# A change to a kernel

A Trainium2 kernel in raw Bass. Each change is traced through the code before it is run; then its result is given, and at the end why.

## The inputs

From the reference program:

~~~python
kernel_name = 'mk_conv_seq_d4_conv_nchw512_r2_6983b7'
~~~

The reference program's inputs, by name, type and shape:

~~~text
x: float32 [8, 256, 32, 32]
L0_conv_w_proj: float32 [256, 768]
L0_conv_b_proj: float32 [768]
L0_conv_w_out: float32 [256, 256]
L0_conv_b_out: float32 [256]
L1_conv_gn_w: float32 [256]
L1_conv_gn_b: float32 [256]
L1_conv_wq: float32 [256, 256]
L1_conv_bq: float32 [256]
L1_conv_wk: float32 [256, 256]
L1_conv_bk: float32 [256]
L1_conv_wv: float32 [256, 256]
L1_conv_bv: float32 [256]
L1_conv_wo: float32 [256, 256]
L1_conv_bo: float32 [256]
L2_conv_f_w: float32 [256, 256]
L2_conv_f_b: float32 [256]
L2_conv_g_w: float32 [256, 256]
L2_conv_g_b: float32 [256]
L2_conv_h_w: float32 [256, 256]
L2_conv_h_b: float32 [256]
L2_conv_o_w: float32 [256, 256]
L2_conv_o_b: float32 [256]
L3_conv_w_qk: float32 [256, 256]
L3_conv_b_qk: float32 [256]
L3_conv_w_v: float32 [256, 256]
L3_conv_b_v: float32 [256]
L3_conv_mix_weight: float32 [2, 32]
L3_conv_w_out: float32 [256, 256]
L3_conv_bn_weight: float32 [256]
L3_conv_bn_bias: float32 [256]
~~~

## The kernel

This version passes the check below. Parts that the changes do not touch are left out, as marked.

~~~python
from contextlib import ExitStack
import concourse.bass as bass
from concourse import mybir
F32 = mybir.dt.float32
F32R = mybir.dt.float32r
ALU = mybir.AluOpType
ACT = mybir.ActivationFunctionType
X = mybir.AxisListType.X
P = 128
B = 8
C = 256
N = 1024
CT = C // P
NT = N // P
HALF = N // 2
HEADS = 8
D = C // HEADS
G = P // D
NG = HEADS // G
IMAX = 96
NMAX = 2 * NT
K0 = IMAX + NMAX
HT = NT // 2
# ... lines 24 to 30 stand in the diff
POOLED = 16
N2 = POOLED * POOLED
def adder(g, half, jt, pair):
    if jt == 0 or jt >= SUMMED:
        return None
    if (g, half) == UNITS[-1]:
        return "pool" if pair == 0 and jt % 2 == 0 else "vector"
    return "pool" if pair == 0 or jt in POOL_BOTH else "vector"
def next_unit(g, half):
    k = UNITS.index((g, half)) + 1
    return UNITS[k] if k < len(UNITS) else None
# ... lines 42 to 48 left out
def tensor_steps():
# ... lines 50 to 52 left out
        s += [("s0", *rows_of(UNITS[0], k))]
    s += [("m0", 0, 0)]
    for u in UNITS:
        for jt in range(NT):
            for pair in range(2):
                s += [("st0", *u, jt, pair)]
                s += [("s0", *rows_of(next_unit(*u), 2 * jt + pair))] if next_unit(*u) else []
# ... lines 60 to 66 stand in the diff
        s += [("qk", layer, t, ct) for t in range(2) for ct in range(CT)]
        s += [("v", 1, 0)] if layer == 1 else []
        s += [("s", layer, it) for it in range(4)] + [("v", layer, 1)] + [("s", layer, it) for it in range(4, NT)]
        s += [("m", layer), ("st", layer, 0), ("st", layer, 1)]
        for n in range(2, NT):
            s += [("st", layer, n), ("pv", layer, n - 2)]
            s += [("den", layer, 0)] if n == 5 else []
        s += [("pv", layer, NT - 2)]
        s += [("den", layer, 1), ("pv", layer, NT - 1)]
    s += [("kt", 0), ("kt", 1), ("qv",), ("mt",), ("g",), ("smt", 0), ("smt", 1), ("z", 0), ("z", 1)]
# ... lines 77 to 86 left out
    for layer in (1, 2):
# ... lines 88 to 100 left out
def vector_steps():
# ... lines 102 to 104 left out
    for u in UNITS:
        last, following = last_unit(*u), next_unit(*u)
        for jt in range(NT):
# ... lines 108 to 112 left out
            s += [("res_lo", *last)] if last and jt == 3 else []
            s += [("x1", 0, ct) for ct in range(CT)] if u == UNITS[-1] and jt == 5 else []
        if following:
            s += [(n, *following) for n in ("neg_hi", "neg_copy", "neg_lo")]
            s += [("max_rows", *following, h) for h in range(G)]
    s += [("stat", 1, 0, ct) for ct in range(CT)]
    s += [(n, *UNITS[-1]) for n in ("rec0", "rows0", "res", "res_lo")]
    s += [("x1", 1, ct) for ct in range(CT)] + [("stat", 1, 1, ct) for ct in range(CT)]
    for layer in (1, 2):
# ... lines 122 to 132 stand in the diff
        s += [("neg_hi", layer), ("neg_copy", layer), ("neg_lo", layer), ("max_in", layer)]
        for n in range(NT - 1):
            s += [("rec", layer, 0)] if n == 5 else []
            s += [("out", layer, 0), ("x", layer, 0, 0), ("x", layer, 0, 1)] if n == 6 else []
            s += [("exp_lo", layer, n)] + ([("add", layer, n)] if n % 4 else [])
        s += [("stat", layer + 1, 0, ct) for ct in range(CT)] + [("feat_lo", layer + 1, 0, ct) for ct in range(CT)]
        s += [("add", layer, NT - 1), ("exp_lo", layer, NT - 1)]
# ... lines 140 to 147 stand in the diff
    s += [("g_lo", 0), ("g_lo", 1), ("smt_lo", 0), ("smt_lo", 1), ("x_lo", 0), ("x_lo", 1)]
    s += [("z_stat", ct, k) for ct in range(CT) for k in range(2)]
    return s
def pool_steps():
    s = [("add0", *u, jt, pair) for u in UNITS for jt in range(NT) for pair in range(2)
         if adder(*u, jt, pair) == "pool"]
# ... lines 154 to 165 left out
    def one(self, *name):
        assert self.todo.pop(0) == name, name
        return 1
def last_reader(name):
    kind, rest = name[0], name[1:]
    return {
        "qk0": ("vector", "qk0_lo", *rest), "v0": ("scalar", "v0_kept", *rest),
        "s0": ("vector", "max0", *rest), "m0": ("vector", "max_rows", *rest, G - 1),
        "st0": ("scalar", "exp0", *rest), "den0": ("vector", "rec0", *rest),
        "ex0": ("vector", "res", *rest), "out0": ("vector", "x1", *rest, CT - 1),
# ... lines 176 to 182 stand in the diff
                    L1_wk, L1_bk, L1_wv, L1_bv, L1_wo, L1_bo, L2_f_w, L2_f_b, L2_g_w, L2_g_b, L2_h_w,
                    L2_h_b, L2_o_w, L2_o_b, L3_w_qk, L3_b_qk, L3_w_v, L3_b_v, L3_mix, L3_w_out,
                    L3_bn_w, L3_bn_b, out):
    tensor, scalar, vector, gps = (Steps(f()) for f in (tensor_steps, scalar_steps, vector_steps, pool_steps))
    tiles = [n for n in tensor.names if not n[0].startswith("pv")]
    place = {n: k for k, n in enumerate(tiles)}
# ... lines 189 to 202 left out
    with ExitStack() as ctx:
        def sb(name, shape, dt=F32):
            return ctx.enter_context(nc.sbuf_tensor(name, shape, dt))
# ... lines 206 to 218 left out
        wo0h = sb("wo0h", [P, CT, C], F32R)
        wo0l = sb("wo0l", [P, CT, C], F32R)
        wqk = {(l, t, s): sb(f"w_{l}{t}{s}", [P, CT, C], F32R) for l in (1, 2) for t in "qkv" for s in "hl"}
        w3h = sb("w3h", [P, CT, C], F32R)
        w3l = sb("w3l", [P, CT, C], F32R)
        ident = sb("ident", [P, P])
        ones = sb("ones", [P, P])
        ones_r = sb("ones_r", [P, P], F32R)
        gn_avg = sb("gn_avg", [P, P])
        gn_rest = sb("gn_rest", [P, P])
        heads_mask = sb("heads_mask", [P, P])
        mix_own = sb("mix_own", [P, P])
        mix_other = sb("mix_other", [P, P])
        mixcol = sb("mixcol", [P, 2])
        mask8 = sb("mask8", [NMAX, NT])
# ... lines 234 to 239 stand in the diff
        max_in = sb("max_in", [P, N], F32R)
        bn_rows = sb("bn_rows", [P, CT, 2 * B, 6])
        raw = sb("raw", [P, N])
        rec0 = sb("rec0", [P, P])
        act = sb("act", [P, CT, N])
        shared = share([("x_in", [P, CT, N], F32)], [("v0", [P, NT, C], F32)])
# ... lines 246 to 248 left out
        shared = share([("side_front", [P, 3 * N + HALF], F32), ("rows0", [P, HT, P], F32)],
                       [("side", [P, 2, CT, N], F32R)])
        side, rows0 = shared["side"], shared["rows0"]
# ... lines 252 to 264 left out
        vh, vl, ph, pl, p12, tmp, acc = (shared[n] for n in ("vh", "vl", "ph", "pl", "p12", "tmp", "acc"))
        kt, zbuf, qv, xp, row_sum, mtm, gh, gl, w3f, wo3 = (
# ... lines 267 to 272 left out
        def col(name, ct=None):
# ... lines 274 to 278 left out
        mv = small[:, 120:124].rearrange("p (t s) -> p t s", t=CT)
# ... lines 280 to 283 left out
        kbar, larger, mix_sum, mix_rec, mix_pi = (pairs[:, 22 + 2 * k:24 + 2 * k] for k in range(5))
# ... lines 285 to 287 left out
        weights_in = sem("weights_in"); vectors_in = sem("vectors_in"); consts_made = sem("consts_made")
        setup_tensor = sem("setup_tensor"); setup_scalar = sem("setup_scalar"); setup_vector = sem("setup_vector")
        tensor_done = sem("tensor_done"); scalar_done = sem("scalar_done")
        vector_done = sem("vector_done"); pool_done = sem("pool_done")
# ... lines 292 to 298 left out
        NVEC = 3 * G + 14 + G + 2
# ... lines 300 to 303 left out
        def _(sp):
# ... lines 305 to 312 left out
            for s, name in enumerate(("bq0", "bk0", "bv0")):
                for h in range(G):
                    sp.dma_start(col(name)[D * h:D * h + D, :], hb[s, h]).then_inc(vectors_in, 16)
            for name, v in (("bo0", L0_b_out), ("gnw", L1_gn_w), ("gnb", L1_gn_b), ("bq1", L1_bq),
                            ("bk1", L1_bk), ("bv1", L1_bv), ("bo1", L1_bo), ("bq2", L2_f_b), ("bk2", L2_g_b),
                            ("bv2", L2_h_b), ("bo2", L2_o_b), ("b3", L3_b_qk), ("bnw", L3_bn_w), ("bnb", L3_bn_b)):
                sp.dma_start(col(name), v.rearrange("(t p) -> p t", p=P)).then_inc(vectors_in, 16)
            for h in range(G):
                sp.dma_start(mixcol[D * h:D * h + D, :], L3_mix.rearrange("m d -> d m")).then_inc(vectors_in, 16)
# ... lines 322 to 341 left out
                sp.wait_ge(tensor_done, tensor.at(b, "pv0", *UNITS[-1], NT - 1))
# ... lines 343 to 369 left out
        def _(pool):
# ... lines 371 to 397 left out
            with pool.Fori(0, B) as b:
                gps.start()
                for u in UNITS:
                    for jt in range(1, SUMMED):
                        for pair in range(2):
# ... lines 403 to 405 left out
                            if u[0] == 1 and jt == 1:
                                pool.wait_ge(tensor_done, tensor.at(b, "den0", 0, u[1]))
# ... lines 408 to 437 left out
        def _(act_e):
            sc = nc.scalar
            ID = ACT.Identity
            def tile_wait(b, *name):
                act_e.wait_ge(tensor_done, tensor.at(b, *name))
                return tile[slot(*name)][:]
            act_e.wait_ge(weights_in, 16 * 13)
            w0 = stage[:, 0:3 * U].rearrange("p (t h s d) -> p t s h d", t=CT, h=HEADS, s=3)
            for ct in range(CT):
                for s in range(3):
                    sc.activation(w0h[:, ct, s, :].rearrange("p (h d) -> p h d", h=HEADS), w0[:, ct, s], ID
                                  ).then_inc(setup_scalar, 1)
            sc.activation(wo0h[:].rearrange("p t n -> p (t n)"), stage[:, 3 * U:4 * U], ID).then_inc(setup_scalar, 1)
            act_e.wait_ge(consts_made, 16)
            sc.activation(ones_r[:], ones[:], ID).then_inc(setup_scalar, 1)
            sc.activation(max_in[:], raw[:], ID).then_inc(setup_scalar, 1)
            flat = lambda w: w[:].rearrange("p t n -> p (t n)")
            for k, dst in enumerate((flat(wqk[1, "q", "h"]), flat(wqk[1, "k", "h"]), acc0[:, 0, 0, 0:U],
                                     flat(wqk[2, "q", "h"]), flat(wqk[2, "k", "h"]), acc0[:, 0, 1, 0:U],
                                     flat(w3h), None, flat(wo3))):
                act_e.wait_ge(setup_tensor, k + 1)
                src = tile[k % SLOTS][:, 0:U]
                src3 = src.rearrange("p (t n) -> p t n", t=CT)
                if k == 7:
                    sc.activation(w3f[:, :, C:], src3, ID).then_inc(setup_scalar, 1)
                else:
                    sc.activation(dst, src, ID).then_inc(setup_scalar, 1)
                if k == 6:
                    sc.activation(w3f[:, :, 0:C], src3, ID).then_inc(setup_scalar, 1)
# ... lines 467 to 472 stand in the diff
                sc.activation(xh[:, ct, :], x_in[:, ct, :], ID).then_inc(setup_scalar, 1)
            sc.activation(pairs[:, 46:47], ones[:, 0:1], ID).then_inc(scalar_done, scalar.count)
            with act_e.Fori(0, B) as b:
                scalar.start()
                def qk0_hi(t, g):
                    sc.activation(qk_r[:, t, 0, g, :], tile_wait(b, "qk0", t, g), ID, bias=col(("bq0", "bk0")[t], g)
                                  ).then_inc(scalar_done, scalar.one("qk0_hi", t, g))
                for g in range(NG):
                    for t in range(2):
                        if g == 0 and t == 1:
                            act_e.wait_ge(z_stored, 16 * b)
                            act_e.wait_ge(x3_stored, 16 * b)
                            act_e.wait_ge(pool_done, gps.before(b, "pool", 6, CT - 1))
                        qk0_hi(t, g)
                act_e.wait_ge(vector_done, vector.before(b, "x_lo", 1))
                for k in range(2):
                    sc.activation(v0[:, 4 * k:4 * k + 4, :].rearrange("p t n -> p (t n)"), tile_wait(b, "v0", k), ID
                                  ).then_inc(scalar_done, scalar.one("v0_kept", k))
                def summed(u, jt, pair):
                    if jt >= SUMMED:
                        act_e.wait_ge(tensor_done, tensor.at(b, "den0", *u))
                    elif adder(*u, max(jt, 1), pair) == "pool":
                        act_e.wait_ge(pool_done, gps.at(b, "add0", *u, max(jt, 1), pair))
                    else:
                        act_e.wait_ge(vector_done, vector.at(b, "add0", *u, max(jt, 1), pair))
                def exp0(u, jt, pair):
                    former = (u, jt - DEPTH) if jt >= DEPTH else (last_unit(*u), jt + NT - DEPTH)
                    if former[0]:
                        act_e.wait_ge(tensor_done, tensor.at(b, "pv0", *former[0], former[1]))
                        summed(*former, pair)
                    sc.activation(p0[:, jt % DEPTH, pair, :], tile_wait(b, "st0", *u, jt, pair), ACT.Exp,
                                  scale=float(D) ** -0.5).then_inc(scalar_done, scalar.one("exp0", *u, jt, pair))
                def pv0_out(g, half):
                    act_e.wait_ge(tensor_done, tensor.at(b, "pv0", g, half, NT - 1))
                    if g == 1:
                        act_e.wait_ge(vector_done, vector.at(b, "res_lo", 0, half))
                    s = slice(half * HALF, (half + 1) * HALF)
                    sc.activation(raw[:, s], pv[:, s], ID).then_inc(scalar_done, scalar.one("pv0_out", g, half))
                def res_hi(g, half):
                    act_e.wait_ge(vector_done, vector.at(b, "res", g, half))
                    s = slice(half * HALF, (half + 1) * HALF)
                    sc.activation(side[:, 0, g, s], raw[:, s], ID, bias=col("bv0", g)
                                  ).then_inc(scalar_done, scalar.one("res_hi", g, half))
                for s in stacked[0] + stacked[1]:
                    act_e.wait_ge(s, 48 * b + 48)
                for u in UNITS:
                    last = last_unit(*u)
# ... lines 520 to 528 left out
                for layer in (1, 2):
                    act_e.wait_ge(vector_done, vector.at(b, "var", layer))
                    sc.activation(y2, veps, ACT.Sqrt).then_inc(scalar_done, scalar.one("std", layer))
                    act_e.wait_ge(vector_done, vector.at(b, "shift", layer))
# ... lines 533 to 537 left out
                    for t in range(2):
                        for ct in range(CT):
                            sc.activation(qk_r[:, t, 0, ct, :], tile_wait(b, "qk", layer, t, ct), ID,
                                          bias=col(f"b{'qk'[t]}{layer}", ct)
                                          ).then_inc(scalar_done, scalar.one("qk_hi", layer, t, ct))
                    def v_hi(l, k):
                        sc.activation(vh[:, 4 * k:4 * k + 4, :].rearrange("p t n -> p (t n)"),
                                      tile_wait(b, "v", l, k), ID).then_inc(scalar_done, scalar.one("v_hi", l, k))
                    def feat_hi(k):
                        dst = side[:, 0] if layer == 1 else xh
                        for ct in range(CT):
                            act_e.wait_ge(vector_done, vector.at(b, "x", layer, k, ct))
# ... lines 550 to 556 left out
                    def pv_out(half):
# ... lines 558 to 560 left out
                        sc.activation(raw[:], pv[:], ID).then_inc(scalar_done, scalar.one("pv_out", layer, half))
                    scale = float(C) ** -0.5 if layer == 1 else 1.0
                    for n in range(NT):
                        if n >= 2:
                            act_e.wait_ge(tensor_done, tensor.at(b, "pv", layer, n - 2))
                            act_e.wait_ge(vector_done, vector.at(b, "exp_lo", layer, n - 2))
                            act_e.wait_ge(vector_done, vector.at(b, "add", layer, n - 2 + (n % 4 == 2)))
# ... lines 568 to 580 left out
                for k in range(2):
                    act_e.wait_ge(vector_done, vector.at(b, "kt_sub", k))
                    v = kt[:, 4 * k:4 * k + 4, :].rearrange("p t n -> p (t n)")
                    sc.activation(v, v, ACT.Exp).then_inc(scalar_done, scalar.one("kt_exp", k))
                act_e.wait_ge(x_loaded, 16 * b + 32)
                for ct in range(CT):
                    sc.activation(xh[:, ct, :], x_in[:, ct, :], ID).then_inc(scalar_done, scalar.one("x_hi", ct))
                act_e.wait_ge(vector_done, vector.at(b, "mix", 3))
                sc.activation(mix_e, logits, ACT.Exp).then_inc(scalar_done, scalar.one("mix_exp"))
                act_e.wait_ge(vector_done, vector.at(b, "mix_pi"))
# ... lines 591 to 594 left out
                for ct in range(CT):
                    sc.activation(qk_r[:, 0, 0, ct, :], tile_wait(b, "smt", ct), ID
                                  ).then_inc(scalar_done, scalar.one("smt_hi", ct))
                for ct in range(CT):
                    sc.activation(zbuf[:, ct, :], tile_wait(b, "z", ct), ID
                                  ).then_inc(scalar_done, scalar.one("z_kept", ct))
                assert not scalar.todo
            act_e.wait_ge(bn_steps, 3)
            sc.activation(y2, veps, ACT.Sqrt).then_inc(bn_steps, 1)
            act_e.wait_ge(bn_steps, 11)
            for b in range(B):
                act_e.wait_ge(bn_in[b % 2], 32 * (b // 2 + 1))
# ... lines 607 to 610 left out
        def _(dve):
            ve = nc.vector
            TT, STT, TS = ve.tensor_tensor, ve.scalar_tensor_tensor, ve.tensor_scalar
            f = lambda ap: ap.bitcast(F32)
            flat = lambda w: w[:].rearrange("p t n -> p (t n)")
            dve.wait_ge(setup_scalar, 7)
            w0 = stage[:, 0:3 * U].rearrange("p (t h s d) -> p t s h d", t=CT, h=HEADS, s=3)
            for ct in range(CT):
                for s in range(3):
                    v = lambda w: w[:, ct, s, :].rearrange("p (h d) -> p h d", h=HEADS)
                    TT(v(w0l), w0[:, ct, s], f(v(w0h)), ALU.subtract).then_inc(setup_vector, 1)
            TT(flat(wo0l), stage[:, 3 * U:4 * U], f(flat(wo0h)), ALU.subtract).then_inc(setup_vector, 1)
            for k, hi, lo in ((0, wqk[1, "q", "h"], wqk[1, "q", "l"]), (1, wqk[1, "k", "h"], wqk[1, "k", "l"]),
                              (3, wqk[2, "q", "h"], wqk[2, "q", "l"]), (4, wqk[2, "k", "h"], wqk[2, "k", "l"]),
                              (6, w3h, w3l)):
                dve.wait_ge(setup_scalar, 10 + k + (k == 6))
                TT(flat(lo), tile[k % SLOTS][:, 0:U], f(flat(hi)), ALU.subtract).then_inc(setup_vector, 1)
            for k in range(2):
                dve.wait_ge(setup_scalar, 20 + k)
                TT(flat(wqk[1 + k, "v", "l"]), tile[k][:, 0:U], f(flat(wqk[1 + k, "v", "h"])), ALU.subtract
                   ).then_inc(setup_vector, 1)
            dve.wait_ge(setup_tensor, 12)
            dve.wait_ge(vectors_in, 16 * NVEC)
            for k in range(2):
                TT(col(f"bvo{k + 1}"), pv[:, 2 * k:2 * k + 2], col(f"bo{k + 1}"), ALU.add).then_inc(setup_vector, 1)
            for m in range(2):
                for dst, src in ((mix_own, m), (mix_other, 1 - m)):
                    v = lambda w: w[:].rearrange("p (h m e) -> p m h e", h=G, m=2)[:, m]
                    TS(v(dst), v(heads_mask), mixcol[:, src:src + 1], None, ALU.mult).then_inc(setup_vector, 1)
            TT(gn_rest[:], ident[:], gn_avg[:], ALU.subtract).then_inc(setup_vector, 1)
            first_rows = ident[:].rearrange("p (h t e) -> p h t e", h=G, e=SEG)[:, :, :, 0]
            TT(seg_own[:], first_rows[:, 0], first_rows[:, 1], ALU.add).then_inc(setup_vector, 1)
            for h in range(2, G):
# ... lines 644 to 651 stand in the diff
            with dve.Fori(0, B) as b:
                vector.start()
                def own(*step):
                    dve.wait_ge(vector_done, vector.at(b, *step))
                def tile_wait(*name):
                    dve.wait_ge(tensor_done, tensor.at(b, *name))
                    return tile[slot(*name)]
                def scalar_wait(*step):
                    dve.wait_ge(scalar_done, scalar.at(b, *step))
                def qk0_lo(t, g):
                    scalar_wait("qk0_hi", t, g)
                    STT(qk_r[:, t, 1, g, :], tile[slot("qk0", t, g)][:], col(("bq0", "bk0")[t], g),
                        f(qk_r[:, t, 0, g, :]), ALU.add, ALU.subtract).then_inc(vector_done, vector.one("qk0_lo", t, g))
# ... lines 665 to 668 left out
                def negate(key, heads, ts, last):
# ... lines 670 to 672 left out
                    TS(hi, m3, -1.0, None, ALU.mult).then_inc(vector_done, vector.one("neg_hi", *key))
                    own("neg_hi", *key)
                    ve.tensor_copy(negmax[:, 0:heads, 0, ts], f(hi)).then_inc(vector_done, vector.one("neg_copy", *key))
# ... lines 676 to 682 left out
                def add0(u, jt, pair):
                    scalar_wait("exp0", *u, jt, pair)
                    if u[0] == 1 and jt == 1:
                        dve.wait_ge(tensor_done, tensor.at(b, "den0", 0, u[1]))
# ... lines 687 to 695 left out
                def max_rows(g, half):
                    ts = slice(half * HT, (half + 1) * HT)
                    negate((g, half), G, ts, ("max0", *rows_of((g, half), G * HT - 1)))
                    t = tile_wait("m0", g, half)
# ... lines 700 to 702 left out
                def inverse0(u):
                    den = tile_wait("den0", *u)
                    ve.reciprocal(rec0[:], den[:, 0:P]).then_inc(vector_done, vector.one("rec0", *u))
# ... lines 706 to 709 left out
                def normalise0(u):
# ... lines 711 to 713 left out
                    TT(raw[:, s], raw[:, s], ex[:, 0:HALF], ALU.mult).then_inc(vector_done, vector.one("res", *u))
                def res_lo(g, half):
                    scalar_wait("res_hi", g, half)
                    s = slice(half * HALF, (half + 1) * HALF)
                    STT(side[:, 1, g, s], raw[:, s], col("bv0", g), f(side[:, 0, g, s]), ALU.add, ALU.subtract
                        ).then_inc(vector_done, vector.one("res_lo", g, half))
# ... lines 720 to 727 left out
                def statistics(layer, k):
                    for ct in range(CT):
                        ve.bn_stats(stats[:, ct, k, :], act[:, ct, k * HALF:(k + 1) * HALF]
                                    ).then_inc(vector_done, vector.one("stat", layer, k, ct))
                def aggregate(layer):
                    own("stat", layer, 1, CT - 1)
                    ve.memset(pairs[:, 45:46], 0.0)
                    for ct in range(CT):
                        ve.bn_aggr(mv[:, ct, :], stats[:, ct]).then_inc(vector_done, vector.one("mv", layer, ct))
# ... lines 737 to 742 left out
                for u in UNITS:
                    last, following = last_unit(*u), next_unit(*u)
# ... lines 745 to 768 left out
                for layer in (1, 2):
                    aggregate(layer)
                    def v_lo(l, k):
                        scalar_wait("v_hi", l, k)
                        v = lambda w: w[:, 4 * k:4 * k + 4, :].rearrange("p t n -> p (t n)")
                        TT(v(vl), tile[slot("v", l, k)][:], f(v(vh)), ALU.subtract
                           ).then_inc(vector_done, vector.one("v_lo", l, k))
                    def feat_lo(l, k):
                        hi, lo = (side[:, 0], side[:, 1]) if l == 2 else (xh, xl)
                        for ct in range(CT):
                            scalar_wait("feat_hi", l, k, ct)
                            s = slice(k * HALF, (k + 1) * HALF)
                            TT(lo[:, ct, s], act[:, ct, s], f(hi[:, ct, s]), ALU.subtract
                               ).then_inc(vector_done, vector.one("feat_lo", l, k, ct))
                    own("mv", layer, 1)
                    if layer == 1:
                        t = tile_wait("gn")
                        ve.tensor_copy(gdev, t[:, 2:4]).then_inc(vector_done, vector.one("gn_dev"))
                        own("gn_dev")
                        TT(gsq, gdev, gdev, ALU.mult).then_inc(vector_done, vector.one("gn"))
                        dve.wait_ge(tensor_done, tensor.at(b, "pv_groups"))
                        TS(veps, t[:, 4:6], 1e-6, None, ALU.add).then_inc(vector_done, vector.one("var", 1))
                        mean = t[:, 0:2]
# ... lines 792 to 799 stand in the diff
                    TT(y1, y0, y0, ALU.mult).then_inc(vector_done, vector.one("newton", layer, 0))
                    own("newton", layer, 0)
                    STT(y2, y1, -0.5, veps, ALU.mult, ALU.mult).then_inc(vector_done, vector.one("newton", layer, 1))
                    own("newton", layer, 1)
                    if layer == 1:
                        STT(inv_std, y2, 1.5, y0, ALU.add, ALU.mult).then_inc(vector_done, vector.one("newton", 1, 2))
                        own("newton", 1, 2)
                        TT(col("scale"), inv_std, col("gnw"), ALU.mult).then_inc(vector_done, vector.one("scale", 1))
                        own("scale", 1)
                        TT(mscale, mean, col("scale"), ALU.mult).then_inc(vector_done, vector.one("offset", 1))
                        own("offset", 1)
                        TT(col("shift"), col("gnb"), mscale, ALU.subtract).then_inc(vector_done, vector.one("shift", 1))
                    else:
                        STT(col("scale"), y2, 1.5, y0, ALU.add, ALU.mult).then_inc(vector_done, vector.one("newton", 2, 2))
# ... lines 814 to 816 left out
                    own("shift", layer)
                    for k in range(2):
                        s = slice(k * HALF, (k + 1) * HALF)
                        for ct in range(CT):
                            if k:
                                own("norm_lo", layer, 0, ct)
                            TS(tmp[:, ct * HALF:(ct + 1) * HALF], act[:, ct, s], col("scale", ct), col("shift", ct),
                               ALU.mult, ALU.add).then_inc(vector_done, vector.one("norm", layer, k, ct))
                        for ct in range(CT):
                            own("norm", layer, k, ct)
# ... lines 827 to 832 stand in the diff
                            STT(qk_r[:, t, 1, ct, :], tile[slot("qk", layer, t, ct)][:], col(f"b{'qk'[t]}{layer}", ct),
                                f(qk_r[:, t, 0, ct, :]), ALU.add, ALU.subtract
                                ).then_inc(vector_done, vector.one("qk_lo", layer, t, ct))
                    if layer == 1:
                        v_lo(1, 0)
                    for it in range(NT):
                        if it == 4:
                            v_lo(layer, 1)
                        t = tile_wait("s", layer, it)
                        ve.tensor_reduce(maxima[:, it:it + 1], t[:], X, ALU.max
# ... lines 843 to 845 left out
                    spread(max_in[0:NMAX, :], t[0:NMAX, 0:P], slice(0, NT)).then_inc(vector_done, vector.one("max_in", layer))
                    def reciprocal(half):
                        den = tile_wait("den", layer, half)
                        ve.reciprocal(den[:, 0:HALF], den[:, 0:HALF]).then_inc(vector_done, vector.one("rec", layer, half))
                    def finish(half):
# ... lines 851 to 853 left out
                        TT(r3, r3, tile[slot("den", layer, half)][:, 0:HALF].rearrange("p (a n) -> p a n", a=1).broadcast_to((P, CT, HALF)),
                           ALU.mult).then_inc(vector_done, vector.one("out", layer, half))
# ... lines 856 to 864 left out
                    def add(n):
# ... lines 866 to 871 left out
                        TT(acc[:], first, p12[:, n % 2, :], ALU.add).then_inc(vector_done, vector.one("add", layer, n))
# ... lines 873 to 887 left out
                    own("x", layer, 1, 1)
                    if layer == 1:
                        statistics(2, 1)
                feat_lo(3, 1)
                kw = kt[:].rearrange("p t (w e) -> p (t w) e", e=WIN)
                W4 = NT * C // WIN // 2
                def wide(ap):
# ... lines 895 to 908 stand in the diff
                t = tile_wait("qv")
                TT(qv[:], t[:].rearrange("p (t n) -> p t n", t=2),
                   b3row[:].rearrange("p (a n) -> p a n", a=1).broadcast_to((P, 2, 2 * C)), ALU.add
                   ).then_inc(vector_done, vector.one("qv_in"))
                def windows(k):
                    w, ws = kw[:, k * W4:(k + 1) * W4, :], win[:, k * W4:(k + 1) * W4]
                    wr = win_r[:, k * W4:(k + 1) * W4]
                    scalar_wait("kt_exp", k)
                    ve.tensor_reduce(ws, w, X, ALU.add).then_inc(vector_done, vector.one("win_sum", k))
                    own("win_sum", k)
                    ve.reciprocal(wr, ws).then_inc(vector_done, vector.one("win_rec", k))
                    own("win_rec", k)
                    TT(w, w, wide(wr), ALU.mult).then_inc(vector_done, vector.one("sm", k))
                windows(0)
                t = tile_wait("mt")
# ... lines 924 to 926 left out
                TT(kbar, t[:, HALF:HALF + CT], col("b3"), ALU.add).then_inc(vector_done, vector.one("kbar"))
                windows(1)
                t = tile_wait("g")
                ve.tensor_copy(logits_in, t[:, HALF:HALF + 4]).then_inc(vector_done, vector.one("mix", 0))
# ... lines 931 to 933 left out
                TT(logits[:, 0:2], logits_in[:, 0:2], larger, ALU.subtract).then_inc(vector_done, vector.one("mix", 2))
                TT(logits[:, 2:4], logits_in[:, 2:4], larger, ALU.subtract).then_inc(vector_done, vector.one("mix", 3))
                scalar_wait("mix_exp")
                TT(mix_sum, mix_e[:, 0:2], mix_e[:, 2:4], ALU.add).then_inc(vector_done, vector.one("mix_sum"))
                own("mix_sum")
                ve.reciprocal(mix_rec, mix_sum).then_inc(vector_done, vector.one("mix_rec"))
# ... lines 940 to 943 left out
                for ct in range(CT):
                    scalar_wait("g_hi", CT - 1)
                    STT(gl[:, ct, :], t[:, ct * C:(ct + 1) * C], mix_pi[:, ct:ct + 1], f(gh[:, ct, :]),
                        ALU.mult, ALU.subtract).then_inc(vector_done, vector.one("g_lo", ct))
# ... lines 948 to 980 left out
            for b in range(B):
                for ct in range(CT):
# ... lines 983 to 985 left out
                    TT(fin[:, b % 2, ct, :], zin[:, b % 2, ct, :], xin3[:, b % 2, ct, :], ALU.add).then_inc(bn_added, 1)
        @block.tensor
        def _(pe):
            mm = nc.tensor.matmul
            halves = [slice(0, HALF), slice(HALF, N)]
            def three(out, lhs, rhs, first=True, last=True, low=None):
                n = len(lhs[0])
                for m, (a, c) in enumerate(((0, 0), (1, 0), (0, 1))):
                    if c and low:
                        low()
                    for kt_ in range(n):
                        ins = mm(out, lhs[a][kt_], rhs[c][kt_], start=first and kt_ == 0 and m == 0,
                                 stop=last and kt_ == n - 1 and m == 2)
                return ins
# ... lines 1000 to 1031 left out
            mm(tile[0][:, 0:P], ones[:], ident[:], start=True, stop=True).then_inc(tensor_done, tensor.count)
            with pe.Fori(0, B) as b:
                tensor.start()
                def scalar_wait(*step):
                    pe.wait_ge(scalar_done, scalar.at(b, *step))
                def vector_wait(*step):
                    pe.wait_ge(vector_done, vector.at(b, *step))
# ... lines 1039 to 1042 left out
                kts = range(CT)
# ... lines 1044 to 1057 left out
                def m0(g, half):
                    vector_wait("neg_lo", g, half)
# ... lines 1060 to 1063 left out
                    ins.then_inc(tensor_done, tensor.one("m0", g, half))
                def st0(g, half, jt, pair):
# ... lines 1066 to 1068 left out
                    for k in range(2):
                        h = 2 * pair + k
                        if jt == 0:
                            vector_wait("max_rows", g, half, h)
# ... lines 1073 to 1075 left out
                def pv0(g, half, jt):
                    scalar_wait("exp0", g, half, jt, 1)
                    if jt == 0 and g == 1:
                        scalar_wait("pv0_out", 0, half)
                    for h in range(G):
                        ins = mm(pv[D * h:D * h + D, halves[half]], v0[:, jt, g * P + D * h:g * P + D * h + D],
                                 p0[:, jt % DEPTH, h // 2, halves[h % 2]], start=jt == 0, stop=jt == NT - 1)
                    ins.then_inc(tensor_done, tensor.one("pv0", g, half, jt))
                def den0(g, half):
                    for pair in range(2):
                        if adder(g, half, SUMMED - 1, pair) == "pool":
                            pe.wait_ge(pool_done, gps.at(b, "add0", g, half, SUMMED - 1, pair))
                        else:
                            vector_wait("add0", g, half, SUMMED - 1, pair)
                    o = free("den0", g, half)
                    for jt in range(SUMMED - 1, NT):
                        if jt >= SUMMED:
                            scalar_wait("exp0", g, half, jt, 1)
                        src = acc0[:, half] if jt < SUMMED else p0[:, jt % DEPTH]
                        for t in range(HT):
                            seg = segment[:, D - SEG - SEG * t:2 * D - SEG - SEG * t]
                            for h in range(G):
                                i = (h % 2) * HALF + t * P
                                ins = mm(o[D * h:D * h + D, 0:P], seg, src[:, h // 2, i:i + P],
                                         start=t == 0 and jt == SUMMED - 1, stop=t == HT - 1 and jt == NT - 1)
                    ins.then_inc(tensor_done, tensor.one("den0", g, half))
                def ex0(g, half):
                    o = free("ex0", g, half)
                    vector_wait("rows0", g, half)
# ... lines 1105 to 1116 stand in the diff
                for g in range(NG):
                    for t in range(2):
                        qk0(t, g)
                def v0_tile(k):
                    o = free("v0", k)
                    for q in range(4):
                        i = slice((4 * k + q) * P, (4 * k + q + 1) * P)
                        ins = three(o[:, q * C:(q + 1) * C], [[v[:, kt_, i] for kt_ in kts] for v in (xh, xl)],
                                    [[w[:, kt_, 2, :] for kt_ in kts] for w in (w0h, w0l)])
# ... lines 1126 to 1131 left out
                for u in UNITS:
                    last, following = last_unit(*u), next_unit(*u)
                    for jt in range(NT):
                        for pair in range(2):
                            st0(*u, jt, pair)
                            if following:
                                s0(*rows_of(following, 2 * jt + pair))
                            if jt and pair == 0:
                                pv0(*u, jt - 1)
                        if last and jt == 1:
# ... lines 1142 to 1151 stand in the diff
                    if layer == 1:
                        vector_wait("mv", 1, 1)
                        o = free("gn")
                        mm(o[:, 0:2], gn_avg[:], mv[:, :, 0], start=True, stop=True)
                        mm(o[:, 2:4], gn_rest[:], mv[:, :, 0], start=True, stop=True)
                        mm(o[:, 4:6], gn_avg[:], mv[:, :, 1], start=True, stop=False
                           ).then_inc(tensor_done, tensor.one("gn"))
                        vector_wait("gn")
                        mm(o[:, 4:6], gn_avg[:], gsq, start=False, stop=True
                           ).then_inc(tensor_done, tensor.one("pv_groups"))
                    def v_tile(k):
                        if layer == 2 and k == 1:
                            vector_wait("feat_lo", 2, 1, CT - 1)
# ... lines 1165 to 1172 left out
                    if layer == 2:
                        vector_wait("feat_lo", 2, 0, CT - 1)
                        v_tile(0)
                    for t in range(2):
                        wh, wl = wqk[layer, "qk"[t], "h"], wqk[layer, "qk"[t], "l"]
                        for ct in range(CT):
                            o = free("qk", layer, t, ct)
                            for k, s in enumerate(halves):
                                low = None
                                if t == 0 and ct == 0:
                                    scalar_wait("norm_hi", layer, k, CT - 1)
                                    low = lambda: vector_wait("norm_lo", layer, k, CT - 1)
# ... lines 1185 to 1199 left out
                    def negated():
                        vector_wait("neg_lo", layer)
                        nc.tensor.transpose(free("m", layer)[0:NMAX, 0:P], negmax[:, 0].rearrange("p s t -> p (s t)"),
                                            ident[:]).then_inc(tensor_done, tensor.one("m", layer))
# ... lines 1204 to 1215 left out
                    def values(n):
                        half, jp = divmod(n, 4)
                        scalar_wait("exp_hi", layer, n)
                        vector_wait("exp_lo", layer, n)
                        if n == 4:
                            scalar_wait("pv_out", layer, 0)
                        if n == 0:
                            vector_wait("v_lo", layer, 1)
# ... lines 1224 to 1230 left out
                    def sums(half):
                        vector_wait("add", layer, 4 * half + 3)
# ... lines 1233 to 1236 left out
                    vector_wait("qk_lo", layer, 1, 1)
# ... lines 1238 to 1240 left out
                    vector_wait("max_in", layer)
# ... lines 1242 to 1249 left out
                    values(NT - 2)
                    sums(1)
                    values(NT - 1)
                for k in range(2):
                    vector_wait("feat_lo", 3, k, CT - 1)
                    o = free("kt", k)
# ... lines 1256 to 1262 stand in the diff
                o = free("qv")
                for k in range(2):
                    for kt_ in kts:
                        ins = mm(o[:, halves[k]], xp[:, kt_, k * P:(k + 1) * P], w3f[:, kt_, :],
                                 start=kt_ == 0, stop=kt_ == CT - 1)
                ins.then_inc(tensor_done, tensor.one("qv"))
                vector_wait("qv_in")
                o = free("mt")
# ... lines 1271 to 1278 left out
                ins.then_inc(tensor_done, tensor.one("mt"))
                vector_wait("kbar")
# ... lines 1281 to 1286 left out
                vector_wait("sm", 1)
# ... lines 1288 to 1293 left out
                vector_wait("smt_lo", 1)
# ... lines 1295 to 1321 left out
~~~

## The check

Each version is built for the chip and then run in the instruction-level simulator with its race detector on. The run must end, and the outputs must be finite and agree with the reference within bounds. A version can fail by a data race, a semaphore race, a deadlock, NaN or inf, wrong values, a read of memory that it has not written, or a refusal by the build. The simulator fills memory that was never written with NaN and refuses most reads of bytes that still belong to an earlier tile. The race detector takes semaphore waits and drains, with what follows from them, as order. Queue order serves between TensorE's matmuls and transposes, except in the row-tile case below; on another engine it does not order a compute instruction's write after an earlier compute instruction's read, whatever the distance. It also counts as data races, when nothing orders them, two engines on one PSUM bank and 32-partition quadrant, reads included; two matmuls from different row tiles of one tiling mode into one bank and quadrant; and two Pool instructions in which different Q7 cores both read or both write the same 16 partitions, the cores being counted from each operand's start partition. A wait on an engine's compute instruction covers its earlier compute instructions. Most reads of SBUF or PSUM bytes last written under another tensor's name are refused, padding included.

## Change 1, to the kernel above

~~~diff
--- before.py
+++ after.py
@@ -24,7 +24,7 @@
 SEG = D // HT
 UNITS = [(g, half) for g in range(NG) for half in range(2)]
 SUMMED = 6
-POOL_BOTH = (2, 4)
+POOL_BOTH = (1, 2, 4)
 DEPTH = 4
 SLOTS = 3
 WIN = 16
@@ -60,7 +60,8 @@
                 s += [("pv0", *u, jt - 1)] if jt and pair == 0 else []
             s += [("ex0", *last_unit(*u))] if last_unit(*u) and jt == 1 else []
             s += [("out0", 0)] if u == UNITS[-1] and jt == 4 else []
-        s += [("pv0", *u, NT - 1)] + ([("m0", *next_unit(*u))] if next_unit(*u) else []) + [("den0", *u)]
+        s += [("pv0", *u, NT - 1), ("m0", *next_unit(*u)), ("den0", *u)] if next_unit(*u) else (
+            [("den0", *u), ("pv0", *u, NT - 1)])
     s += [("ex0", *UNITS[-1]), ("out0", 1)]
     for layer in (1, 2):
         s += [("gn",), ("pv_groups",)] if layer == 1 else [("v", 2, 0)]
@@ -122,11 +123,11 @@
         s += [("mv", layer, 0), ("mv", layer, 1)]
         s += [("gn_dev",), ("gn",)] if layer == 1 else []
         s += [("var", layer)]
-        s += [("feat_lo", 2, 1, ct) for ct in range(CT)] + [("v_lo", 2, 0)] if layer == 2 else []
         s += [("inv_std", layer), ("newton", layer, 0), ("newton", layer, 1), ("newton", layer, 2)]
         s += [("scale", layer), ("offset", layer), ("shift", layer)] if layer == 1 else [("shift", layer)]
         for k in range(2):
             s += [("norm", layer, k, ct) for ct in range(CT)] + [("norm_lo", layer, k, ct) for ct in range(CT)]
+        s += [("v_lo", 2, 0)] + [("feat_lo", 2, 1, ct) for ct in range(CT)] if layer == 2 else []
         s += [("qk_lo", layer, t, ct) for t in range(2) for ct in range(CT)]
         s += [("v_lo", 1, 0)] if layer == 1 else []
         s += [("max", layer, it) for it in range(4)] + [("v_lo", layer, 1)] + [("max", layer, it) for it in range(4, NT)]
@@ -140,8 +141,8 @@
         s += [("rec", layer, 1), ("out", layer, 1), ("x", layer, 1, 0), ("x", layer, 1, 1)]
         s += [("stat", 2, 1, ct) for ct in range(CT)] if layer == 1 else []
     s += [("feat_lo", 3, 1, ct) for ct in range(CT)]
-    s += [("kt_in", 0), ("win_max", 0), ("kt_sub", 0)] + [("stat", 3, 1, ct) for ct in range(CT)]
-    s += [("mv", 3, 0), ("mv", 3, 1), ("kt_in", 1), ("win_max", 1), ("kt_sub", 1), ("qv_in",)]
+    s += [("win_max", 0), ("kt_sub", 0)] + [("stat", 3, 1, ct) for ct in range(CT)]
+    s += [("mv", 3, 0), ("mv", 3, 1), ("win_max", 1), ("kt_sub", 1), ("qv_in",)]
     s += [("win_sum", 0), ("win_rec", 0), ("sm", 0), ("mt_in",), ("kbar",)]
     s += [("win_sum", 1), ("win_rec", 1), ("sm", 1)]
     s += [("mix", k) for k in range(4)] + [("mix_sum",), ("mix_rec",), ("mix_pi",)]
@@ -176,7 +177,7 @@
         "gn": ("vector", "offset", 1),
         "qk": ("vector", "qk_lo", *rest), "s": ("vector", "max", *rest), "v": ("vector", "v_lo", *rest),
         "m": ("vector", "max_in", *rest), "st": ("scalar", "exp" if rest[-1:] != (NT - 1,) else "exp_hi", *rest), "den": ("vector", "out", *rest),
-        "kt": ("vector", "kt_in", *rest), "qv": ("vector", "qv_in"), "mt": ("vector", "kbar"),
+        "kt": ("vector", "kt_sub", *rest), "qv": ("vector", "qv_in"), "mt": ("vector", "kbar"),
         "g": ("vector", "g_lo", CT - 1), "smt": ("vector", "smt_lo", *rest), "z": ("scalar", "z_kept", *rest),
     }[kind]
 def conv_seq_kernel(nc, x, L0_w_proj, L0_b_proj, L0_w_out, L0_b_out, L1_gn_w, L1_gn_b, L1_wq, L1_bq,
@@ -234,6 +235,7 @@
         segment = sb("segment", [P, 2 * D - SEG])
         seg_own = sb("seg_own", [P, HT])
         cols = sb("cols", [P, 48])
+        b3_parts = sb("b3_parts", [P, C], F32R)
         b3row = sb("b3row", [P, 2 * C])
         pool_w = sb("pool_w", [P, POOLED, POOLED])
         small = sb("small", [P, 128])
@@ -467,6 +469,8 @@
             for k in range(2):
                 act_e.wait_ge(setup_tensor, 10 + k)
                 sc.activation(flat(wqk[1 + k, "v", "h"]), tile[k][:, 0:U], ID).then_inc(setup_scalar, 1)
+            act_e.wait_ge(vectors_in, 16 * NVEC)
+            sc.activation(b3_parts[:], b3row[:, 0:C], ID).then_inc(setup_scalar, 1)
             act_e.wait_ge(x_loaded, 16)
             act_e.wait_ge(setup_tensor, 12)
             for ct in range(CT):
@@ -644,8 +648,11 @@
                 dve.wait_ge(setup_vector, 20 + h)
                 TT(seg_own[:], seg_own[:], first_rows[:, h], ALU.add).then_inc(setup_vector, 1)
             TT(mask8[:], ident[0:NMAX, 0:NT], ident[0:NMAX, NT:NMAX], ALU.add).then_inc(setup_vector, 1)
+            dve.wait_ge(setup_scalar, 22)
+            low = b3_parts[D:2 * D, :]
+            TT(low, b3row[D:2 * D, 0:C], f(low), ALU.subtract).then_inc(setup_vector, 1)
             for ct in range(CT):
-                dve.wait_ge(setup_scalar, 22 + ct)
+                dve.wait_ge(setup_scalar, 23 + ct)
                 TT(xl[:, ct, :], x_in[:, ct, :], f(xh[:, ct, :]), ALU.subtract).then_inc(setup_vector, 1)
             ve.memset(small[:], 0.0)
             ve.memset(pairs[:, 47:48], 1.0).then_inc(vector_done, vector.count)
@@ -792,8 +799,6 @@
                     else:
                         TS(veps, mv[:, :, 1], 1e-5, None, ALU.add).then_inc(vector_done, vector.one("var", 2))
                         mean = mv[:, :, 0]
-                        feat_lo(2, 1)
-                        v_lo(2, 0)
                     scalar_wait("std", layer)
                     ve.reciprocal(y0, y2).then_inc(vector_done, vector.one("inv_std", layer))
                     own("inv_std", layer)
@@ -827,6 +832,9 @@
                             scalar_wait("norm_hi", layer, k, ct)
                             TT(xl[:, ct, s], tmp[:, ct * HALF:(ct + 1) * HALF], f(xh[:, ct, s]), ALU.subtract
                                ).then_inc(vector_done, vector.one("norm_lo", layer, k, ct))
+                    if layer == 2:
+                        v_lo(2, 0)
+                        feat_lo(2, 1)
                     for t in range(2):
                         for ct in range(CT):
                             scalar_wait("qk_hi", layer, t, ct)
@@ -895,14 +903,11 @@
                     return ap.rearrange("p (w a) -> p w a", a=1).broadcast_to((P, W4, WIN))
                 for k in range(2):
                     t = tile_wait("kt", k)
-                    TT(kt[:, 4 * k:4 * k + 4, :], t[:].rearrange("p (t n) -> p t n", t=4),
-                       b3row[:, 0:C].rearrange("p (a n) -> p a n", a=1).broadcast_to((P, 4, C)), ALU.add
-                       ).then_inc(vector_done, vector.one("kt_in", k))
-                    own("kt_in", k)
                     w, wm = kw[:, k * W4:(k + 1) * W4, :], win[:, k * W4:(k + 1) * W4]
-                    ve.tensor_reduce(wm, w, X, ALU.max).then_inc(vector_done, vector.one("win_max", k))
+                    w_in = t[:].rearrange("p (w e) -> p w e", e=WIN)
+                    ve.tensor_reduce(wm, w_in, X, ALU.max).then_inc(vector_done, vector.one("win_max", k))
                     own("win_max", k)
-                    TT(w, w, wide(wm), ALU.subtract).then_inc(vector_done, vector.one("kt_sub", k))
+                    TT(w, w_in, wide(wm), ALU.subtract).then_inc(vector_done, vector.one("kt_sub", k))
                     if k == 0:
                         statistics(3, 1)
                         aggregate(3)
@@ -1105,12 +1110,17 @@
                     mm(o[:, 0:HALF], heads_mask[:], rows0[:], start=True, stop=True
                        ).then_inc(tensor_done, tensor.one("ex0", g, half))
                 def out0(k):
-                    scalar_wait("res_hi", 1, k)
-                    vector_wait("res_lo", 1, k)
                     o = free("out0", k)
-                    for ct in range(CT):
-                        ins = three(o[:, halves[ct]], [[w[:, kt_, ct * P:(ct + 1) * P] for kt_ in kts] for w in (wo0h, wo0l)],
-                                    [[side[:, part, kt_, halves[k]] for kt_ in kts] for part in range(2)])
+                    for g, part_w, part in ((0, 0, 0), (0, 1, 0), (0, 0, 1), (1, 0, 0), (1, 1, 0), (1, 0, 1)):
+                        if (g, part_w) == (1, 0):
+                            if part == 0:
+                                scalar_wait("res_hi", 1, k)
+                            else:
+                                vector_wait("res_lo", 1, k)
+                        for ct in range(CT):
+                            ins = mm(o[:, halves[ct]], (wo0h, wo0l)[part_w][:, g, ct * P:(ct + 1) * P],
+                                     side[:, part, g, halves[k]], start=(g, part_w, part) == (0, 0, 0),
+                                     stop=(g, part) == (1, 1))
                     ins.then_inc(tensor_done, tensor.one("out0", k))
                 pe.wait_ge(scalar_done, scalar.before(b, "x_hi", CT - 1))
                 pe.wait_ge(vector_done, vector.before(b, "x_lo", CT - 1))
@@ -1142,10 +1152,13 @@
                             ex0(*last)
                         if not following and jt == 4:
                             out0(0)
-                    pv0(*u, NT - 1)
                     if following:
+                        pv0(*u, NT - 1)
                         m0(*following)
-                    den0(*u)
+                        den0(*u)
+                    else:
+                        den0(*u)
+                        pv0(*u, NT - 1)
                 ex0(*UNITS[-1])
                 out0(1)
                 for layer in (1, 2):
@@ -1256,7 +1269,10 @@
                     for q in range(4):
                         i = slice((4 * k + q) * P, (4 * k + q + 1) * P)
                         ins = three(o[:, q * C:(q + 1) * C], [[v[:, kt_, i] for kt_ in kts] for v in (xh, xl)],
-                                    [[w[:, kt_, :] for kt_ in kts] for w in (w3h, w3l)])
+                                    [[w[:, kt_, :] for kt_ in kts] for w in (w3h, w3l)], last=False)
+                        for part in range(2):
+                            r = slice(D * part, D * part + 1)
+                            ins = mm(o[:, q * C:(q + 1) * C], ones_r[r, :], b3_parts[r, :], start=False, stop=part == 1)
                     ins.then_inc(tensor_done, tensor.one("kt", k))
                 pe.wait_ge(pool_done, gps.at(b, "pool", 6, CT - 1))
                 pe.wait_ge(w3_back, 32 * b + 32)
~~~

### Trace

1. Hunks in order.
- `POOL_BOTH` gains 1: `add0` for jt=1, pair 1 moves from VectorE to Pool (`acc0`, `p0`, `pool_done`).
- `tensor_steps`: the last unit has `den0` before `pv0(NT-1)`.
- `vector_steps`: `v_lo(2,0)` and `feat_lo(2,1)` move behind `norm_lo`.
- `vector_steps`: `kt_in` is removed.
- `last_reader["kt"]` becomes `kt_sub`.
- New SBUF tensor `b3_parts` [128, 256] F32R.
- ScalarE setup: waits on `vectors_in`, writes `b3_parts`, adds one to `setup_scalar`.
- VectorE setup: rewrites `b3_parts[32:64]`, adds one to `setup_vector`; the `xl` waits become 23+ct.
- VectorE body: the two calls move; `win_max` and `kt_sub` read the PSUM tile directly.
- `out0`: six groups of matmuls, with the waits placed between them.
- TensorE unit loop follows the new step order.
- `kt` tile: `three(..., last=False)`, then two K=1 matmuls from partitions 0 and 32.

2. `POOL_BOTH`. Do both sides agree on who adds? `pool_steps`, `summed` and `den0` all call `adder`. For units (0,0), (0,1), (1,0), `adder(jt=1, pair=1)` is now "pool". The printed Pool loop runs `range(1, SUMMED)` and has `if u[0] == 1 and jt == 1: pool.wait_ge(tensor_done, ... "den0", 0, u[1])`, which mirrors VectorE's guard. At jt=3, pair 1 belongs to VectorE after Pool's jt=2, a hand-over the old tuple also needed. The hand-over waits and the jt=1 first-add form on Pool are left out (lines 408 to 437). The printed lines show no fault here.

3. Last unit (1,1): `den0` before `pv0(7)`. `den0` waits for `add0` at jt=5 and `exp0` at jt=6 and 7. `exp0(jt=7)` waits on `pv0(3)` and `st0(7)`, both issued earlier, so there is no cycle.
- Slots: `pv` names are filtered out of `tiles`, so `place` is unchanged.
- `pv0_out(1,1)` waits on `tensor.at("pv0",1,1,7)`, which is recomputed from the list.
- The SP wait on `pv0(UNITS[-1], 7)` now also covers `den0`, which is stronger than before.
- `ex0` waits on `rows0`, which follows `rec0` and `den0`. `res` needs `pv0_out`, and `pv0(7)` is issued before `ex0`.
The reorder holds.

4. Moving `v_lo(2,0)` and `feat_lo(2,1)`. TensorE order in layer 2 is v(2,0), qk00, qk01, qk10, qk11. With `SLOTS = 3`, qk10 reuses the slot of v(2,0) and waits on `v_lo(2,0)`.
- `v_lo(2,0)` now follows `norm_lo`, which needs ScalarE `norm_hi`. `norm_hi` needs VectorE `shift`, not qk10.
- `v_lo(2,0)` waits on `v_hi(2,0)`. Its place on ScalarE is left out. It previously had to precede the completion of `inv_std`, so it lies before the `qk_hi` steps.
- `feat_lo(2,1)` is awaited by `v_tile(1)`, after four `s` tiles. Those need `qk_lo`, which comes later on VectorE.
- `feat_lo(2,1)` reads `act` and `side[:,0]`. `norm` writes `tmp`, and `norm_lo` writes `xl`, so neither operand is overwritten.
The step list order (`v_lo`, then `feat_lo` 0, 1) matches the code. No cycle appears.

5. Setup counts. `setup_scalar` takes 6+1 = 7, then `ones_r` and `max_in` give 9. The k loop gives 9 more: k=6 increments twice, at 16 and 17, matching `10 + 6 + 1`, and k=7 gives 18. The V weights would then give 19 and 20, but VectorE waits on `20 + k`. Lines 467 to 468 are not printed and can hold one increment (19). That fits the old `22 + ct` for `xh`, with V at 20 and 21. So `b3_parts` is 22 and `xh` is 23 and 24, as the new waits say.
- `setup_vector` gains one after `mask8`. The waits `20 + h` lie before it. TensorE's first body waits use `vector.before(b, "x_lo", ...)`, met by the final memset, which covers earlier VectorE instructions.
- Some other `setup_scalar` or `setup_vector` waits are left out.

6. Who writes `b3row[:, 0:C]` before ScalarE reads it? `NVEC = 3*G + 14 + G + 2`: the printed DMAs account for 12+14+4 = 30, and the last 2 are left out. A wait for the full 16·32 is met only when all of them have landed. VectorE waits on the same value before its own read of `b3row[32:64]`. Both SBUF inputs of the new `TT` start at partition 32, the same quadrant. The `TT` runs in place after `setup_scalar >= 22`. Row 0 holds the high part and row 32 the low part, so the two parts sum to the bias. The F32R output follows the pattern of `w0l`.

7. `out0`. For ct=0, `halves[0]` is 512 fp32, one bank; ct=1 uses the next bank. `start` is set only for (0,0,0), once per bank, so no group clears another's bits. `stop` is set only on (1,0,1).
- The terms are wh·hi, wl·hi and wh·lo for each g, as in `three`.
- The g=0 matmuls now run before the `res_hi(1,k)` and `res_lo(1,k)` waits. Is `side[:, :, 0, k]` ordered? `pv0(1,k,0)` waits on `pv0_out(0,k)` only. But `out0(k)` follows `ex0(1,k)`, which waits on VectorE `rows0(1,k)`. That step comes after `res_lo(0,k)` on VectorE: `res_lo(0,0)` falls in unit (0,1) at jt=3, and `res_lo(0,1)` in unit (1,0). `res_lo` itself waits on `res_hi`.
The wait in `ex0` orders both halves.

8. `kt` on VectorE. `w_in` is [128, 64, 16], with W4 = 8·256/16/2 = 64. The `TT` has one PSUM input and one SBUF input, which is legal. The removed `kt_in` was the first write to `kt`. That write is now `kt_sub`, which stands behind the same `tile_wait("kt", k)`. The slot is released by `kt_sub`, the last reader.

9. `kt` on TensorE, b=0, k=0, q=0. The output is `o[:, 0:256]`, bank 0 of the tile, 128 partitions.
- `three` issues 6 matmuls with K=128.
- part 0: `ones_r[0:1, :]` and `b3_parts[0:1, :]`, K=1, start partition 0, so row tile 0.
- part 1: `ones_r[32:33, :]` and `b3_parts[32:33, :]`, K=1, start partition 32, so row tile 32.
The Trainium skill, "TensorE: Matmul & The Clock Gate", states that the row position follows the operands' start partition and that small-K matmuls in distinct row groups run concurrently. Both have K=1 and M=128, hence one tiling mode, and both write the same columns, bank and four quadrants.
Does anything order them? The loop has no wait or drain between the two `mm` calls, and only the final `ins` increments `tensor_done`. The Trainium skill, "PSUM — Partial Sum Buffer", says that different row tiles must not access one bank at once and that software must synchronise them. The check excludes queue order across row tiles and counts such a pair as a data race. This recurs for q=1 to 3 and for k=1.

10. Accumulation bits. q=1's `start` clears bank 0 after q=0's bias matmuls are issued, and nothing adds to q=0 afterwards, so the arithmetic would be right apart from step 9. A start partition of 32 is a permitted tile position. Whether F32R with K=1 is accepted at build is something the Trainium skill does not say.

11. Weighing. Steps 2 to 8 close on printed lines or rest on omitted ones. Step 9 does not depend on the schedule: the two bias matmuls come from row tiles 0 and 32 into one bank and quadrant with no semaphore between them, first at `kt` k=0, q=0 of batch 0. A build refusal would come earlier but has no support in the printed lines. The forecast is a data race on the `kt` PSUM bank.

Verdict before the run: it fails with a data race (chance of passing: 10 in 100).

### Result

The version failed with a data race.

~~~text
PsumBankConflict: PSUM bank conflict (core 0): PE WRITE(tile1) and the earlier PE WRITE(tile1) both use PSUM bank 2, partitions 0-31, and nothing orders them: the earlier instruction is PE instruction #1462 and engine PE is only synchronized with PE instructions through #1429. PSUM collision: two Tensor Engine matmuls from different row tiles (stationary operands at SBUF partitions 0 and 32, tiling mode 32x128) write the same PSUM bank quadrant (partitions 0-127 and 0-127) without ordering. The PE array runs different row tiles of one tiling mode concurrently; on trn2 this is NRT error 1004 (PSUM_COLLISION) at 4 or more fp32 columns per matmul and silently wrong sums at 1-2 columns.
Prior Instruction I-5301 :  PE Matmult out=[dt.float32@tile1_set:[[1024, 128], [1, 256]]] in=[dt.float32r@b3_parts_set:[[256, 1], [1, 256]], dt.float32r@ones_r_set:[[128, 1], [1, 128]]] start_tensor_calc=False stop_tensor_calc=False tile_size=(32, 128) tile_position=(0, 0) 
Current Instruction I-5302 :  PE Matmult out=[dt.float32@tile1_set:[[1024, 128], [1, 256]]] in=[dt.float32r@b3_parts_set+8192:[[256, 1], [1, 256]], dt.float32r@ones_r_set+4096:[[128, 1], [1, 128]]] start_tensor_calc=False stop_tensor_calc=True tile_size=(32, 128) tile_position=(32, 0) 
~~~

## Trying a fix

Step 9 found it: I-5301 and I-5302, the two bias matmuls from `b3_parts` partitions 0 and 32, hit `tile1`, PSUM bank 2, unordered. A repair must remove the second row tile. One K=128 matmul over both parts, scaled by 1/64, needs neither a wait nor more SBUF.

~~~diff
--- before.py
+++ after.py
@@ -471,5 +471,5 @@
                 sc.activation(flat(wqk[1 + k, "v", "h"]), tile[k][:, 0:U], ID).then_inc(setup_scalar, 1)
             act_e.wait_ge(vectors_in, 16 * NVEC)
-            sc.activation(b3_parts[:], b3row[:, 0:C], ID).then_inc(setup_scalar, 1)
+            sc.activation(b3_parts[:], b3row[:, 0:C], ID, scale=1.0 / (2 * D)).then_inc(setup_scalar, 1)
             act_e.wait_ge(x_loaded, 16)
             act_e.wait_ge(setup_tensor, 12)
@@ -650,6 +650,6 @@
             TT(mask8[:], ident[0:NMAX, 0:NT], ident[0:NMAX, NT:NMAX], ALU.add).then_inc(setup_vector, 1)
             dve.wait_ge(setup_scalar, 22)
-            low = b3_parts[D:2 * D, :]
-            TT(low, b3row[D:2 * D, 0:C], f(low), ALU.subtract).then_inc(setup_vector, 1)
+            low = b3_parts[2 * D:P, :]
+            STT(low, b3row[2 * D:P, 0:C], 1.0 / (2 * D), f(low), ALU.mult, ALU.subtract).then_inc(setup_vector, 1)
             for ct in range(CT):
                 dve.wait_ge(setup_scalar, 23 + ct)
@@ -1271,7 +1271,5 @@
                         ins = three(o[:, q * C:(q + 1) * C], [[v[:, kt_, i] for kt_ in kts] for v in (xh, xl)],
                                     [[w[:, kt_, :] for kt_ in kts] for w in (w3h, w3l)], last=False)
-                        for part in range(2):
-                            r = slice(D * part, D * part + 1)
-                            ins = mm(o[:, q * C:(q + 1) * C], ones_r[r, :], b3_parts[r, :], start=False, stop=part == 1)
+                        ins = mm(o[:, q * C:(q + 1) * C], ones_r[:], b3_parts[:], start=False, stop=True)
                     ins.then_inc(tensor_done, tensor.one("kt", k))
                 pe.wait_ge(pool_done, gps.at(b, "pool", 6, CT - 1))
~~~

Every `kt` matmul now has K=128, so no pair comes from different row tiles. Rows 0 to 63 add the high part and rows 64 to 127 the low part, each 64 times 1/64, a power of two. Semaphore counts and SBUF size stay as they were. The left-out fill must cover all rows of `b3row` and `ones`, as the old `kt_in` suggests for `b3row`. A second fault hidden later in the batch, or in left-out waits, remains the main risk. Chance of passing: 84 in 100.

The patched version passed the check.

The run confirms that one K=128 bias matmul per `q` removes the race; the patched version was not run on a chip. The patch cures the fault and adds no wait. It gives up only the K=1 form. "A repair must remove the second row tile" is too strong: a semaphore wait between the two matmuls would also order them. That the fill of `b3row` and `ones` covers all rows rests on left-out lines.

## Why change 1 failed

The deciding rule is in the message and in the Trainium skill, "PSUM — Partial Sum Buffer": different row tiles must not use one bank at once, and software must order them. The kernel before the change had no such pair, since VectorE added the bias in `kt_in`.

A chip would be harmed too: the page reports error 1004 from 4 fp32 columns up, and these matmuls write 256.

The trace in hindsight. Step 9 decided it, by the real cause.

Step 5 is false in "The k loop gives 9 more" and "Lines 467 to 468 are not printed". The tuple has nine entries and k=6 increments twice, giving 10; `flat(wo3)` at k=8 makes 19. Those lines are printed in the diff. The totals 20 to 24 stand.

Step 7 is false in "waits on `pv0_out(0,k)` only": `pv0` also waits on `exp0(1,k,0,1)`.

Steps 2, 4 and 6 rested on left-out lines: Pool's add, the ScalarE order, the load of `b3row`. The patched version keeps the changes of steps 2 and 4 and the waits of step 6, with the low part moved to rows 64 to 127. It passed the check, though no run tested them alone. Step 10's doubt is settled: the build took F32R with K=1, since the failing run reached those matmuls.

To carry over. When a change adds small-K matmuls whose operands start at different partitions (0 and 32 here), check whether they write the same PSUM bank and quadrant. Queue order does not separate row tiles of one tiling mode. A semaphore wait between them, different banks or quadrants, or one row tile for both, as with a single full-height matmul, removes the collision.
